# A change to a kernel

A Trainium2 kernel in raw Bass. Each change is traced through the code before it is run; then its result is given, and at the end why.

## The inputs

From the reference program:

~~~python
kernel_name = 'mk_metaformer_d2_conv_nchw256_r4_7bec02'
~~~

The reference program's inputs, by name, type and shape:

~~~text
x: float32 [16, 64, 16, 16]
L0_conv_w_qkv: float32 [768, 64]
L0_conv_w_out: float32 [64, 256]
L0_conv_b_out: float32 [64]
L0_ffn_W_gat: float32 [64, 16]
L0_ffn_att_src: float32 [4, 4]
L0_ffn_att_dst: float32 [4, 4]
L0_ffn_b_gat: float32 [16]
L0_ffn_ln_gamma: float32 [16]
L0_ffn_ln_beta: float32 [16]
L0_ffn_W1: float32 [4, 64, 128]
L0_ffn_b1: float32 [4, 128]
L0_ffn_W2: float32 [4, 128, 64]
L0_ffn_b2: float32 [4, 64]
L0_ffn_edge_index: int32 [2, 262144]
L1_conv_W_qkv: float32 [384, 64]
L1_conv_W_out: float32 [64, 128]
L1_conv_b_out: float32 [64]
L1_conv_g_norm: float32 [64]
L1_conv_g_out: float32 [64]
L1_ffn_Wg: float32 [64, 8]
L1_ffn_bg: float32 [8]
L1_ffn_W1: float32 [8, 64, 256]
L1_ffn_b1: float32 [8, 256]
L1_ffn_W2: float32 [8, 256, 64]
L1_ffn_b2: float32 [8, 64]
~~~

## The kernel

This version passes the check below. Parts that the changes do not touch are left out, as marked.

~~~python
import math
from contextlib import ExitStack
import concourse.bass as bass
from concourse import mybir
F32 = mybir.dt.float32
BF16 = mybir.dt.bfloat16
F16 = mybir.dt.float16
FP8 = mybir.dt.float8e4
I32 = mybir.dt.int32
ALU = mybir.AluOpType
ACT = mybir.ActivationFunctionType
X = mybir.AxisListType.X
RMAX = bass.bass_isa.ReduceOp.max
P = 128
B, C, HW = 16, 64, 256
NODES = B * HW
NT = NODES // P
QT = 8
NQ = NT // QT
# ... lines 20 to 23 left out
NE1, HID1 = 8, 256
NH1 = HID1 // P
RING = 12
# ... lines 27 to 41 left out
NPART = 3
# ... lines 43 to 46 left out
FV = F0 + HEADS
# ... lines 48 to 83 left out
def metaformer(nc, ins, table_s, table_d, out):
    (x, w_qkv0, w_out0, b_out0, W_gat, att_src, att_dst, b_gat, ln_gamma, ln_beta, W1_0, b1_0, W2_0, b2_0,
     edges, w_qkv1, w_out1, b_out1, g_norm, g_out, Wg, bg, W1_1, b1_1, W2_1, b2_1) = ins
    with ExitStack() as ctx:
# ... lines 88 to 90 left out
        def sem(name):
            if name not in sems:
                sems[name] = ctx.enter_context(nc.semaphore(name))
            return sems[name]
        PS = ctx.enter_context(nc.psum_tensor("PS", [P, 8, 512], F32))
# ... lines 96 to 111 left out
        mhalf = sb("mhalf", [P, QT])
        bst = sb("bst", [P, NT, 6])
# ... lines 114 to 119 left out
        b1r1 = sb("b1r1", [NE1 * NH1, P])
        wkvT0 = sb("wkvT0", [P, 512])
        wqkvT1 = sb("wqkvT1", [P, 384])
        cols = sb("cols", [P, 3 * C + NE0 + NE1 * NH1])
# ... lines 124 to 132 left out
        b2x3 = sb("b2x3", [3 * NE1, C])
        b2s = sb("b2s", [C + 3 * NE1, 3, C], BF16)
# ... lines 135 to 137 left out
        wg = sb("wg", [P, NE1])
        bgb = sb("bgb", [P, NE1])
# ... lines 140 to 143 left out
        xt = sb("xt", [P, NT, C])
        xn = sb("xn", [P, NT, C])
        sq = sb("sq", [P, NT, C])
        num = sb("num", [P, 2, NT, FV])
        red = sb("red", [P, 8, NT])
        xq = sb("xq", [P, NODES // 2])
# ... lines 150 to 153 left out
        oute = sb("oute", [P, NT, NE0, C])
# ... lines 155 to 157 left out
        ekt = big[:, 2048:4096].rearrange("p (a t n) -> p a t n", a=2, t=QT)
# ... lines 159 to 169 left out
        pairs = sq[:, :, :].rearrange("p t c -> p (t c)")[:, 0:2 * P].rearrange("p (k n) -> p k n", k=2)
        acc_s = big[0:FM, 0:NV]
        rings = [big[:, 512 * k:512 * (k + 1)] for k in range(8)] + [wide[:, 4096 + 512 * k:4096 + 512 * (k + 1)]
                                                                     for k in range(RING - 8)]
        words = wide[:, NT * NE0 * C - 4 * HC:].bitcast(I32).rearrange("p (k n) -> p k n", k=4)
        ob = big[:, 4096:6144]
        gT = wide[0:C + 3 * NE1, 6144:7168].bitcast(BF16)
# ... lines 177 to 182 left out
        w1_1 = keys[:, 0:NE1 * HID1]
        w2_1 = big2[:, :].rearrange("p (e k n) -> p e k n", e=NE1, k=NH1)
# ... lines 185 to 200 left out
        tab_s = sb("tab_s", [P, NT, FS])
        tab_d = sb("tab_d", [P, NT, FD])
# ... lines 203 to 222 left out
        parts = msg[:, :].rearrange("p (a j k f) -> p a j k f", a=2, k=NPART, f=FV)
        bounds = msg[:, 0:4 * GC].bitcast(I32).rearrange("p (a c) -> p a c", a=2)
        pick = msg[0:C + 3 * NE1, 0:NE1 * P].rearrange("p (e n) -> p e n", e=NE1)
        gparts = msg[:, NE1 * P:NE1 * P + NT * 3 * NE1].rearrange("p (t a e) -> p t a e", t=NT, a=3)
        nod = sb("nod", [P, 6, NT, HEADS])
        dres = nod[:, 5, :, :].rearrange("p (t u) h -> p t u h", u=2)
        sc = iota_v[:, :].bitcast(F32).rearrange("p (k t e) -> p k t e", k=4, t=NT)
        rows_d = nc.dram_tensor("rows_dram", (GC, P), BF16, kind="Internal").ap()
        deal_d = nc.dram_tensor("deal_dram", ((CC + 1) * 2 * P,), F32, kind="Internal").ap()
        hid0 = xn[:, 0:XT0 * NE0 // C, :].rearrange("p t c -> p (t c)").rearrange("p (e n) -> p e n", e=NE0)
        block = ctx.enter_context(nc.Block())
        def hidden_bank(m):
            return PS[:, (0, 1, 2, 7)[m % 4], :]
# ... lines 236 to 242 stand in the diff
            return PS[:, (0, 1, 4, 5)[u % 4], :]
        def qe(u):
            return big[:, 4096 + 512 * (u % 4):4096 + 512 * (u % 4 + 1)].rearrange("p (k d) -> p k d", d=HEAD_DIM)
        def half_rows(h):
            return slice(C * h, C * (h + 1))
        def rounds_before(stage):
            return NQ * ("ln3r", "ln4").index(stage)
        def chunks_before(stage):
            return NQ * ("ln0", "ln1", "ln2").index(stage)
        def units_before(L):
            return 2 * NQ if L == "c1" else 0
# ... lines 254 to 259 stand in the diff
        def bc(ap, axis, n):
            a = ap.unsqueeze(axis)
            shape = list(a.shape)
            shape[axis] = n
            return a.broadcast_to(shape)
        def one_hot_of(n, j):
            a, b = SPANS[EB * n + j]
            at = (n % 2) * half + j * SPAN_MAX
            return one_v[:, at:at + b - a]
        def row_turned(k):
# ... lines 270 to 275 left out
        def row(v, n=P):
            return v.unsqueeze(0).broadcast_to([n, v.shape[0]])
        @block.sync
        def _(sp):
            ei = edges.rearrange("a (p n) -> p a n", p=P)
            for h in range(2):
                sp.dma_start(xq[half_rows(h), :].rearrange("c (b n) -> c b n", b=B),
# ... lines 283 to 311 left out
            for dst, src in (
                (b2x3[0:NE1, :], b2_1), (b2x3[NE1:2 * NE1, :], b2_1), (b2x3[2 * NE1:, :], b2_1),
                (wg[0:C, :], Wg), (wg[C:P, :], Wg), (bgb[:, :], row(bg)),
# ... lines 315 to 345 left out
            sp.dma_start(last[:, :], table_s[NODES - 1:NODES, :].broadcast_to([P, FS])).then_inc(sem("last_in"), 16)
# ... lines 347 to 356 left out
            for tile in (pick, b2s):
                sp.dma_start(tile[gate_rows(1), :, :], tile[gate_rows(0), :, :]).then_inc(sem("spread_rows_in"), 16)
            sp.wait_ge(sem("sums_read"), 1)
            for h in range(2):
                sp.dma_start(w1_1[C * h:C * (h + 1), :].rearrange("p (e n) -> p e n", e=NE1),
# ... lines 362 to 364 left out
            for p in range(4):
                sp.wait_ge(sem("y_made"), p + 1)
# ... lines 367 to 372 left out
        def _(pool):
# ... lines 374 to 401 left out
            def split_weights():
# ... lines 403 to 407 left out
                def split(src, n, parts, r0, r1):
# ... lines 409 to 422 left out
            def inverse_roots(stage, scale, eps):
                for q in range(NQ):
# ... lines 425 to 427 left out
                    nc.gpsimd.tensor_tensor(r, var, mhalf[:, 0:QT], ALU.pow).then_inc(sem("ln_rstd"), 1)
# ... lines 429 to 469 left out
            nc.gpsimd.memset(pick[gate_rows(0), :, :], 0.0).then_inc(sem("pick_steps"), 1)
# ... lines 471 to 480 left out
        def _(act):
# ... lines 482 to 491 left out
            def last_quarter(stage):
                act.wait_ge(sem(f"{stage}_root"), 1)
                for t in range(QT * (NQ - 1), NT):
                    ins = nc.scalar.activation(xn[:, t, :], xt[:, t, :], ACT.Identity, scale=red[:, 3, t:t + 1],
                                               bias=red[:, 6, t:t + 1])
# ... lines 497 to 499 left out
            nc.scalar.copy(wkvT0[:, :], PS[:, 4, :]).then_inc(sem("weights_made"), 1)
            nc.scalar.copy(wqkvT1[:, :], PS[:, 5, 0:384]).then_inc(sem("weights_made"), 1)
            nc.scalar.copy(cols[:, 0:3 * C], PS[:, 6, 0:3 * C]).then_inc(sem("weights_made"), 1)
            nc.scalar.copy(cols[:, 3 * C:], PS[:, 6, 3 * C:3 * C + NE0 + NE1 * NH1]).then_inc(sem("weights_made"), 1)
            def channel_major(stage, scale=None):
                for k in range(NQ):
                    act.wait_ge(sem("cm_turned"), chunks_before(stage) + k + 1)
                    src = PS[:, 6 + k % 2, :]
                    dst = xq[:, 512 * k:512 * (k + 1)]
                    if scale is None:
                        ins = nc.scalar.copy(dst, src)
# ... lines 511 to 513 left out
            def pixel_softmax(L, G, yscale=1.0):
                N = NQ * G
                for u in range(N + 1):
                    v = u - 1
                    if u >= 1:
# ... lines 519 to 521 left out
                        nc.scalar.copy(ekt[:, v % 2, 4:8, :], PS[:, 5, :].rearrange("p (t n) -> p t n", n=P))\
                            .then_inc(sem("att_ekt_a"), 1)
                    if u < N:
                        q, g = u // G, u % G
# ... lines 526 to 528 left out
                        for b in range(QB):
                            nc.scalar.activation(ek[:, u % 2, HW * b:HW * (b + 1)].rearrange("p (a n) -> p a n", a=2),
                                                 PS[:, 2 * (u % 2):2 * (u % 2) + 2, P * b:P * (b + 1)],
                                                 ACT.Exp, bias=nmx[:, u, b:b + 1],
                                                 accum_out=ksum[:, g, QB * q + b:QB * q + b + 1])\
                                .then_inc(sem("att_kexp"), 1)
                    if u >= 1:
                        q, g = v // G, v % G
# ... lines 537 to 546 left out
            for k, (a, b) in enumerate(KT):
                nc.scalar.copy(dealt[0:b - a, k, :].rearrange("p (a n) -> p a n", a=2),
                               bc(PS[0:b - a, 5, P * k:P * (k + 1)], 1, 2)).then_inc(sem("keys_copied"), 1)
            for h in range(2):
                act.wait_ge(sem("c0_mmade"), h + 1)
                nc.scalar.copy(MT[:, 8 * h:8 * (h + 1), :], PS[:, 6 + h, :].rearrange("p (b n) -> p b n", n=C))\
                    .then_inc(sem("c0_mt"), 1)
            act.wait_ge(sem("keys_turned"), 2)
            nc.scalar.copy(mixed, PS[:, 5, 0:CC]).then_inc(sem("keys_copied"), 1)
            def row_copy(k):
                a, b = SLABS[k]
                act.wait_ge(sem("row_turned"), k + 1)
                nc.scalar.copy(rowT[0:b - a, k, :], row_turned(k)).then_inc(sem("row_copied"), 1)
# ... lines 560 to 564 left out
            for k in range(2):
                nc.scalar.copy(tab_s.rearrange("p (i h) f -> p h i f", h=2)[:, k, :, :], scores[k][:, :, 0:FS]).then_inc(sem("tab_s_made"), 1)
            for k in range(2):
                nc.scalar.copy(tab_d.rearrange("p (i h) f -> p h i f", h=2)[:, k, :, 0:HEADS], scores[k][:, :, FS:W24])\
                    .then_inc(sem("tab_d_made"), 1)
            row_copy(0)
            def edge_exps(i, b):
                act.wait_ge(sem("edge_scores"), i + 1)
                act.wait_ge(sem("const0"), 4)
                nc.scalar.activation(exps[:, b, :, :], es[:, 2, :, :], ACT.Exp).then_inc(sem("edge_exps"), 1)
            def message_part(i, b, k):
                act.wait_ge(sem("values_made" if k == 0 else "first_rests"), i + 1)
                nc.scalar.copy(parts[:, b, :, k, :], vrest[:, :, :] if k else val[:, b, :, :]).then_inc(sem(f"part{k}"), 1)
# ... lines 578 to 581 left out
            def expert_out(m):
                act.wait_ge(sem("o0_made"), m + 1)
                nc.scalar.copy(wide[:, NE0 * C * m:NE0 * C * (m + 1)],
                               PS[:, 6 + m % 2, 0:NE0 * C]).then_inc(sem("oute_made"), 1)
            def count_copy(k, dst, src):
                act.wait_ge(sem("counts"), k + 1)
                nc.scalar.copy(dst, src).then_inc(sem("counts_copied"), 1)
# ... lines 589 to 600 left out
            for n in range(NBLK):
# ... lines 602 to 612 left out
                if n in (3, 5):
                    k = (n - 3) // 2
                    act.wait_ge(sem("node_scores"), k + 1)
                    nc.scalar.activation(nod[:, 2 + k, :, :], nod[:, k, :, :], ACT.Exp).then_inc(sem("node_exps"), 1)
# ... lines 617 to 629 left out
            nc.scalar.copy(acc_s[:, 0:NV // 2], PS[0:FM, 0:2, :].rearrange("p a n -> p (a n)")).then_inc(sem("acc_a"), 1)
            act.wait_ge(sem("gate_in0"), 1)
            nc.scalar.activation(sc[:, 2, :, 0:NE0], sc[:, 1, :, 0:NE0], ACT.Exp).then_inc(sem("gate_exp0"), 1)
            last_quarter("ln2")
            channel_major("ln2", gn1[:, 0:1])
            for u in range(8 + 1):
                if u < 8:
                    act.wait_ge(sem("q_shifted"), u + 1)
                    nc.scalar.activation(qe(u), qe(u), ACT.Exp).then_inc(sem("q_exp"), 1)
                if u >= 1:
                    act.wait_ge(sem("q_turned"), u)
                    nc.scalar.copy(qc[:, 512 * (u - 1):512 * u], PS[:, 2 + (u - 1) % 2, :]).then_inc(sem("qc_made"), 1)
            pixel_softmax("c1", 1, gn1[:, 0:1])
            squares("ln3r")
            squares("ln4")
            for q in range(NQ):
                act.wait_ge(sem("xq_turned"), q + 1)
                nc.scalar.copy(xq[:, 512 * q:512 * (q + 1)], PS[:, 5 + q % 3, :]).then_inc(sem("xq_made"), 1)
            def hidden_gelu(m):
                act.wait_ge(sem("h1_made"), m + 1)
                if m >= RING:
                    act.wait_ge(sem("h1_used"), (m - RING) // 4 * 4 + 4)
# ... lines 652 to 672 stand in the diff
            pe.wait_ge(sem("ident_made"), 1)
            pe.wait_ge(sem("x_in"), 32)
            for q in range(NQ):
                if q >= 2:
                    pe.wait_ge(sem("xt_made"), q - 1)
                for i in range(QT // 2):
                    ins = tr(PS[:, q % 2, P * i:P * (i + 1)], xq[:, 512 * q + P * i:512 * q + P * (i + 1)], ident[:, :])
                ins.then_inc(sem("xt_turned"), 1)
            pe.wait_ge(sem("conv_weights_in"), 160)
            for g in range(4):
                ins = tr(PS[:, 4, P * g:P * (g + 1)], wkv0[:, g, :, :].rearrange("p k c -> p (k c)"), ident[:, :])
            ins.then_inc(sem("weights_turned"), 1)
            for g in range(3):
                ins = tr(PS[:, 5, P * g:P * (g + 1)], wqkv1[:, g, :, :].rearrange("p k c -> p (k c)"), ident[:, :])
            ins.then_inc(sem("weights_turned"), 1)
            for g in range(2):
                tr(PS[:, 6, C * g:C * (g + 1)], wo0[:, P * g:P * (g + 1)], ident[0:C, 0:C])
            tr(PS[:, 6, 2 * C:3 * C], wo1[:, :], ident[0:C, 0:C])
            tr(PS[:, 6, 3 * C:3 * C + NE0], b1r0[:, :], ident[0:NE0, 0:NE0])
            n1 = NE1 * NH1
            tr(PS[:, 6, 3 * C + NE0:3 * C + NE0 + n1], b1r1[:, :], ident[0:n1, 0:n1]).then_inc(sem("weights_turned"), 1)
            def channel_major(stage, first):
                for k in range(NQ):
                    if k < NQ - 1:
# ... lines 697 to 701 left out
                    elif k == 0:
                        first()
                    for i in range(4):
                        t = QT * k + 2 * i
                        ins = tr(PS[:, 6 + k % 2, P * i:P * (i + 1)], xn[:, t:t + 2, :].rearrange("p a c -> p (a c)"),
                                 ident[:, :])
                    ins.then_inc(sem("cm_turned"), 1)
            def keys_of(L, G, wk, stage, u):
                q, g = u // G, u % G
# ... lines 711 to 713 left out
                for h in range(2):
                    r = half_rows(h)
                    ins = mm(PS[:, 2 * (u % 2) + h, :], wk(g)[r, :], xq[r, 512 * q:512 * (q + 1)],
                             start=True, stop=True)
                ins.then_inc(sem("att_kmade"), 1)
            def context_of(L, G, u):
                q, g = u // G, u % G
# ... lines 721 to 723 left out
                for i in range(QT):
                    ins = tr(PS[:, 4 + i // 4, P * (i % 4):P * (i % 4 + 1)], ek[:, u % 2, P * i:P * (i + 1)], ident[:, :])
# ... lines 726 to 730 left out
                for j in range(QB // 2):
                    for s in range(2):
                        for h in range(2):
                            i = 2 * (2 * j + h) + s
                            ins = mm(PS[half_rows(h), 6, P * j:P * (j + 1)], xn[:, QT * q + i, :], ekt[:, u % 2, i, :],
                                     start=(s == 0), stop=(s == 1), skip_group_check=True)
                ins.then_inc(sem("att_ymade"), 1)
            def attention(L, G, wk, wv, wo, stage, after=lambda u: None):
                N = NQ * G
                for u in range(N + 3):
                    if u < N:
                        keys_of(L, G, wk, stage, u)
                    if 1 <= u <= N:
                        context_of(L, G, u - 1)
                    if 2 <= u <= N + 1:
                        q, g = (u - 2) // G, (u - 2) % G
# ... lines 747 to 749 left out
                        mm(PS[:, 7, :], wv(g), Ys[L == "c1"][:, g, QB * q:QB * (q + 1), :].rearrange("c b n -> c (b n)"),
                           start=True, stop=True).then_inc(sem("att_cmade"), 1)
                    if u >= 3:
                        q, g = (u - 3) // G, (u - 3) % G
                        pe.wait_ge(sem("att_ctx"), units_before(L) + u - 2)
                        if u > N:
                            pe.wait_ge(sem("att_t"), units_before(L) + u - 3)
                        for b in range(QB):
                            ins = mm(PS[:, 4, C * b:C * (b + 1)], ctxT[:, g, QB * q + b, :], wo[:, g, :],
# ... lines 759 to 764 left out
            def keys_dealt(u):
                if u == 8:
                    pe.wait_ge(sem("top_found"), CC // TOP)
                    for k, (a, b) in enumerate(KT):
                        ins = tr(PS[0:b - a, 5, P * k:P * (k + 1)], keys[:, a:b], ident[:, :])
# ... lines 770 to 774 left out
            for h in range(2):
                for g in range(2):
                    for k in range(2):
                        ins = mm(PS[half_rows(k), 6 + h, :], wq0[:, g, :],
# ... lines 779 to 783 left out
            for k, (a, b) in enumerate(KT):
                ins = tr(PS[:, 5, a:b], dealt_in[0:b - a, k, :], ident[0:b - a, 0:b - a])
# ... lines 786 to 788 left out
            for k in range(NQ // 2):
                for h in range(2):
                    mm(PS[:, 2 * k + h, :].rearrange("p (t c) -> p t c", c=C), ones[:, :], bc(b2bias[:, NE0 * C:], 1, QT),
                       start=True, stop=False, skip_group_check=True)
                for i in range(QT):
                    b = QT * k + i
                    for h in range(2):
                        r = half_rows(h)
                        ins = mm(PS[:, 2 * k + h, C * i:C * (i + 1)], xq[r, P * b:P * (b + 1)], MT[r, b, :],
                                 start=False, stop=True, skip_group_check=True)
                ins.then_inc(sem("c0_out"), 1)
            def row_turn(k):
                a, b = SLABS[k]
                pe.wait_ge(sem("rows_ready"), k + 1)
                tr(row_turned(k), rowb[:, a:b], ident_b[:, :]).then_inc(sem("row_turned"), 1)
            channel_major("ln1", lambda: None)
            pe.wait_ge(sem("cm_xc"), chunks_before("ln1") + NQ)
            pe.wait_ge(sem("wgat_made"), 2)
            W24 = FS + HEADS
            for t in range(NT):
                i, r = t // 2, half_rows(t % 2)
                ins = mm(PS[:, t % 2, W24 * i:W24 * (i + 1)], xq[r, P * i:P * (i + 1)], wgat[r, :],
# ... lines 811 to 843 left out
            def histogram(c):
                pe.wait_ge(sem("planes_made"), 32 * (c + 1))
                for q in range(HC // 2):
                    ins = mm(count_acc, codes[:, 0, q, :], codes[:, 1, q, :],
                             start=False, stop=False, skip_group_check=True)
                if c == NHC - 1:
                    ins = mm(count_acc, zeros[:, 0:P], zeros[:, 0:P], start=False, stop=True)
                ins.then_inc(sem("counts" if c == NHC - 1 else "planes_used"), 1)
            def hidden0(k):
# ... lines 853 to 855 left out
                elif g >= 1:
                    pe.wait_ge(sem("oute_made"), OT * g)
                for h in range(2):
                    r, n = half_rows(h), XT0 // 2
                    ins = mm(PS[:, 6 + h, 0:n], w1_0[r, e, :], xq[r, n * g:n * (g + 1)], start=True, stop=True)
                ins.then_inc(sem("h0_made"), 1)
            def second0(m):
# ... lines 863 to 867 left out
                mm(o, ones[:, :], b2bias[:, 0:NE0 * C], start=True, stop=False, skip_group_check=True)
                at = XT0 // 2 * (i % 2) + P * (i // 2)
                for e in range(NE0):
                    ins = mm(o[:, C * e:C * (e + 1)], hid0[:, e, at:at + P], w2_0[:, e, :],
# ... lines 872 to 886 left out
            for k in range(4):
                mm(PS[0:FM, k, :], zeros[:, 0:FM], zeros[:, :], start=True, stop=False)
            mm(count_acc, zeros[:, 0:P], zeros[:, 0:P], start=True, stop=False)
# ... lines 890 to 899 left out
            for n in range(NBLK):
# ... lines 901 to 910 left out
                if n == NHC:
                    pe.wait_ge(sem("counts_copied"), 1)
                    mm(count_turned, pairs[:, 0, :], digit_row[:, :, :].rearrange("p a n -> p (a n)"),
                       start=True, stop=True).then_inc(sem("counts"), 1)
                if n == NHC + 1:
                    pe.wait_ge(sem("counts_copied"), 2)
                    by_digit = pairs[:, 1, :].rearrange("p (a t u) -> p a u t", a=2, u=2)
                    for u in range(2):
                        for a in range(2):
                            ins = mm(count_nodes[C * u:C * (u + 1), :], digit_row[:, a, :], by_digit[:, a, u, :],
# ... lines 921 to 932 left out
            for k in range(4):
                ins = mm(PS[0:FM, k, :], zeros[:, 0:FM], zeros[:, :], start=False, stop=True)
# ... lines 935 to 938 left out
            for j in range(NVT):
                ins = mm(PS[:, 4 + j // 8, FU * (j % 8):FU * (j % 8 + 1)], acc_s[:, P * j:P * (j + 1)], fold[:, :],
# ... lines 941 to 943 left out
            for q in range(NQ):
                pe.wait_ge(sem("oute_gated"), q + 1)
                for e in range(NE0):
                    ins = mm(PS[:, q, :].rearrange("p (t c) -> p t c", c=C), ident[:, :],
                             oute[:, QT * q:QT * (q + 1), e, :], start=(e == 0), stop=(e == NE0 - 1))
                ins.then_inc(sem("oute_summed"), 1)
            channel_major("ln2", lambda: None)
            for w in range(NQ + 1):
                if w < NQ:
# ... lines 953 to 955 left out
                    for i in range(4):
                        for h in range(2):
                            r, t = half_rows(h), 4 * w + i
                            ins = mm(queries(2 * w + h)[:, P * i:P * (i + 1)], xq[r, P * t:P * (t + 1)], wqkvT1[r, 0:P],
# ... lines 960 to 962 left out
                if w >= 1:
                    for v in (2 * w - 2, 2 * w - 1):
# ... lines 965 to 967 left out
                        for i in range(4):
                            ins = tr(PS[:, 2 + v % 2, P * i:P * (i + 1)],
# ... lines 970 to 972 left out
            def output1(q):
                pe.wait_ge(sem("att_t"), units_before("c1") + q + 1)
                pe.wait_ge(sem("att_kexp"), QB * units_before("c1") + QB * NQ)
                for i in range(QT):
                    t = QT * q + i
                    at = 512 * (2 * q + i % 2) + P * (i // 2)
                    ins = mm(PS[:, q, C * i:C * (i + 1)], qc[:, at:at + P], T[:, 0, t // 2, :], start=True, stop=True)
                ins.then_inc(sem("c1_out"), 1)
            attention("c1", 1, lambda g: wqkvT1[:, P:2 * P], lambda g: wqkvT1[0:C, 2 * P:3 * P], woT1, "ln2",
                      after=lambda u: output1(u - NQ) if u >= NQ else None)
            output1(NQ - 1)
            for q in range(NQ + 1):
                if q < NQ:
                    pe.wait_ge(sem("ln4_xn"), q + 1)
                    for i in range(4):
                        t = QT * q + 2 * i
                        ins = tr(PS[:, 5 + q % 3, P * i:P * (i + 1)], xn[:, t:t + 2, :].rearrange("p a c -> p (a c)"),
                                 ident[:, :])
                    ins.then_inc(sem("xq_turned"), 1)
                if q >= 1:
                    pe.wait_ge(sem("xq_made"), q)
                    for t in range(QT * (q - 1), QT * q):
# ... lines 995 to 1001 stand in the diff
                if m >= 4:
                    pe.wait_ge(sem("h1_gelu"), m - 3)
                r = slice(C * (n % 2), C * (n % 2 + 1))
                mm(hidden_bank(m), w1_1[r, P * k:P * (k + 1)], xq[r, 512 * (n // 2):512 * (n // 2 + 1)],
                   start=True, stop=True).then_inc(sem("h1_made"), 1)
            def spread(G):
                if G >= 1:
                    pe.wait_ge(sem("h1_gated"), 4 * G)
                for h in range(2):
                    n, k = tokens_chunk(4 * G + h)
                    pe.wait_ge(sem("gT_made"), n // 2 + 1)
# ... lines 1013 to 1019 stand in the diff
                    for h in range(2):
                        mm(PS[C * h:C * (h + 1), 5 + p % 2, P * i:P * (i + 1)], xt[:, QT * p + 2 * i + h, :], ident[:, :],
                           start=(i == 0), stop=False, skip_group_check=True)
                for j in range(3):
                    for h in range(2):
                        n = 2 * p + h
                        mm(PS[C * h:C * (h + 1), 5 + p % 2, :], b2s[gate_rows(h), j, :], gates_of(n),
                           start=False, stop=False, skip_group_check=True)
            def second1(m):
                n, k = tokens_chunk(m)
                p, h = n // 2, n % 2
# ... lines 1031 to 1041 stand in the diff
                             gparts[:, QT * k + i, :, :].rearrange("p a e -> p (a e)"), ident_b[:, :])
# ... lines 1043 to 1051 stand in the diff
                pe.wait_ge(sem("h1_gated"), 4 * G + 4)
                if 4 * G + 4 < M1:
                    spread(G + 1)
                for m in range(4 * G, 4 * G + 4):
# ... lines 1056 to 1063 stand in the diff
            steps = [0]
            def then(ins):
                steps[0] += 1
                ins.then_inc(sem("dve_steps"), 1)
                dve.wait_ge(sem("dve_steps"), steps[0])
            for g in range(4):
                s = slice(32 * g, 32 * g + 32)
                if g == 0:
                    then(V.memset(blocks[:, :], 0.0))
                ins = V.memset(blocks[s, s], 1.0)
# ... lines 1074 to 1115 left out
            def keep_spans(a, b):
                s, above, below = srt[:, a:b], dec[:, 0, a:b], dec[:, 1, a:b]
                then(V.tensor_tensor(above, s, bounds[:, 0, a:b], ALU.is_gt))
# ... lines 1119 to 1121 left out
                V.tensor_tensor(far[:, a:b], s, keys[:, a:b], ALU.subtract).then_inc(sem("far_made"), 1)
            def decode(k0, a, b):
                k, kept = dec[:, 0, a:b], dec[:, 1, a:b]
                ki, w, u = deci[:, 0, a:b], deci[:, 1, a:b], deci[:, 2, a:b]
                yield V.tensor_scalar(kept, k0, 0.5, None, ALU.is_gt)
                yield V.tensor_scalar(ki, k0, -1.0, 0.0, ALU.add, ALU.max)
                yield V.tensor_scalar(w, ki, P - 1, 5, ALU.bitwise_and, ALU.logical_shift_left)
                yield V.tensor_scalar(u, ki, 7, NT - 1, ALU.logical_shift_right, ALU.bitwise_and)
# ... lines 1130 to 1135 left out
                yield V.tensor_scalar(side[:, a:b, 0], u, 0.5, None, ALU.is_lt)
# ... lines 1137 to 1153 left out
            def sums(q, src, stage):
                T8 = slice(QT * q, QT * (q + 1))
                then(V.tensor_reduce(red[:, 0, T8], src[:, T8, :], X, ALU.add))
                then(V.tensor_scalar(red[:, 1, T8], red[:, 0, T8], -1.0 / C, None, ALU.mult))
                V.tensor_tensor(xn[:, T8, :], src[:, T8, :], bc(red[:, 1, T8], 2, C), ALU.add)\
                    .then_inc(sem("ln_centred"), 1)
            def scaled(q, stage, signal):
                T8 = slice(QT * q, QT * (q + 1))
                dve.wait_ge(sem("ln_rstd"), rounds_before(stage) + q + 1)
                V.tensor_tensor(xn[:, T8, :], xn[:, T8, :], bc(red[:, 3, T8], 2, C), ALU.mult)\
                    .then_inc(sem(signal), 1)
            def layer_norm(stage, ready, after=None):
                for q in range(NQ):
                    ready(q)
                    sums(q, xt, stage)
                for q in range(NQ):
# ... lines 1170 to 1179 left out
            def norm_of_tiles(stage, ready, scale, eps):
                for q in range(NQ):
                    ready(q)
                    for t in range(QT * q, QT * (q + 1)):
                        ins = V.bn_stats(bst[:, t, :], xt[:, t, :])
                then(ins)
                odd, less, var, r, h, tmp, bias = (red[:, k, :] for k in range(7))
                V.tensor_tensor(less, bst[:, :, 1], bst[:, :, 4], ALU.add)
                V.tensor_tensor(var, bst[:, :, 2], bst[:, :, 5], ALU.add)
                then(V.tensor_tensor(odd, bst[:, :, 1], bst[:, :, 4], ALU.subtract))
# ... lines 1190 to 1193 left out
                inverse_root(var, r, h, tmp)
                V.tensor_tensor(bias, less, r, ALU.mult).then_inc(sem(f"{stage}_root"), 1)
                for q in range(NQ - 1):
                    T8 = slice(QT * q, QT * (q + 1))
                    then(V.tensor_tensor(xn[:, T8, :], xt[:, T8, :], bc(less[:, T8], 2, C), ALU.add))
                    V.tensor_tensor(xn[:, T8, :], xn[:, T8, :], bc(r[:, T8], 2, C), ALU.mult)\
# ... lines 1200 to 1203 left out
            fold_hi = sq[:, :, :].rearrange("p t c -> p (t c)")[:, 0:EC // 2]
            def edge_keys(k):
                if k == 0:
                    V.tensor_scalar(live, src_i, float(NODES - 1) - 0.5, None, ALU.is_lt)
                    then(V.tensor_scalar(key2, dst_i, NV - 0.5, -float((NODES - 1) * NODES), ALU.is_gt, ALU.mult))
                elif k == 1:
                    then(V.scalar_tensor_tensor(out=rows, in0=dst_i, scalar=float(2 * NODES), in1=key2, op0=ALU.mult,
                                                op1=ALU.add))
                elif k == 2:
# ... lines 1213 to 1223 left out
            def pixel_attention(L, G, between=lambda u, late: None):
                N = NQ * G
                for u in range(N + 3):
# ... lines 1227 to 1246 left out
                    if u >= 3:
# ... lines 1248 to 1255 left out
                        V.tensor_tensor(T[:, g, QB * q:QB * (q + 1), :],
                                        PS[:, 4, 0:QB * C].rearrange("p (b n) -> p b n", n=C),
                                        bc(r, 2, C), ALU.mult).then_inc(sem("att_t"), 1)
# ... lines 1259 to 1347 left out
            def scores(r, ad, guard, done):
# ... lines 1349 to 1351 left out
                V.tensor_tensor(e3, e2, guard, ALU.subtract).then_inc(sem("edge_scores"), 1)
            def values(i, r, b, sides, done):
# ... lines 1354 to 1356 left out
                V.tensor_tensor(v[:, :, :, 0:F0].rearrange("p j u (h e) -> p j u h e", e=NE0),
                                bc(gs[:, r, :, HEADS:FS].rearrange("p j (h e) -> p j h e", e=NE0), 2, 2),
                                bc(v[:, :, :, F0:FV], 4, NE0), ALU.mult).then_inc(sem("values_made"), 1)
# ... lines 1360 to 1364 left out
            def second_rest(i, b):
                dve.wait_ge(sem("first_rests"), i + 1)
                dve.wait_ge(sem("part1"), i + 1)
                V.tensor_tensor(parts[:, b, :, 2, :], vrest[:, :, :], parts[:, b, :, 1, :], ALU.subtract)\
                    .then_inc(sem("st_made"), 1)
            def digit_planes(c):
# ... lines 1371 to 1377 left out
                for k in range(4):
                    V.tensor_tensor(words[:, k, :], ones_i[:, :].broadcast_to([P, HC]), words[:, k, :],
# ... lines 1380 to 1390 left out
            def node_scores(k):
                if k:
                    dve.wait_ge(sem("last_in"), 16)
                a = tab_s[:, :, 0:HEADS] if k == 0 else bc(last[:, 0:HEADS], 1, NT)
# ... lines 1395 to 1408 left out
            then(V.tensor_tensor(nod[:, 4, :, :], tab_d[:, :, 0:HEADS], bc(gmax[:, 1, :], 1, NT), ALU.add))
# ... lines 1410 to 1413 left out
            for n in range(NBLK):
# ... lines 1415 to 1435 left out
                if n == NHC:
                    dve.wait_ge(sem("far_made"), 2)
                    V.tensor_reduce(flagf[:, 0:1], keys[:, GC:2 * GC + CC + EC], X, ALU.max).then_inc(sem("rest_max"), 1)
            dve.wait_ge(sem("rest_all"), 1)
            V.tensor_scalar(flagi[:, :], flagf[:, 1:2], 0.5, None, ALU.is_gt).then_inc(sem("flag_made"), 1)
# ... lines 1441 to 1479 left out
            then(V.scalar_tensor_tensor(out=nod[:, 3, :, :], in0=nod[:, 3, :, :], scalar=0.25, in1=bc(cnt[:, :], 2, HEADS),
# ... lines 1481 to 1490 left out
            then(V.tensor_tensor(by_head(num[:, 1, :, 0:F0]), by_head(h_self), bc(nod[:, 2, :, :], 3, NE0), ALU.mult))
            then(V.tensor_tensor(num[:, 0, :, 0:F0], num[:, 0, :, 0:F0], num[:, 1, :, 0:F0], ALU.add))
            then(V.tensor_tensor(by_head(num[:, 1, :, 0:F0]), by_head(bc(h_last, 1, NT)), bc(nod[:, 3, :, :], 3, NE0),
# ... lines 1494 to 1498 left out
            then(V.reciprocal(nod[:, 4, :, :], num[:, 0, :, F0:FV]))
            then(V.tensor_tensor(by_head(num[:, 0, :, 0:F0]), by_head(num[:, 0, :, 0:F0]), bc(nod[:, 4, :, :], 3, NE0),
                                 ALU.mult))
            agg = num[:, 0, :, 0:F0]
            tmp = num[:, 1, :, 0:F0]
            then(V.tensor_tensor(agg, agg, bc(gat_rows[:, 0, :], 1, NT), ALU.add))
            then(V.tensor_reduce(red[:, 0, :], agg, X, ALU.add))
            then(V.tensor_scalar(red[:, 1, :], red[:, 0, :], -1.0 / F0, None, ALU.mult))
            then(V.tensor_tensor(agg, agg, bc(red[:, 1, :], 2, F0), ALU.add))
            then(V.tensor_tensor(tmp, agg, agg, ALU.mult))
            then(V.tensor_reduce(red[:, 0, :], tmp, X, ALU.add))
            then(V.tensor_scalar(red[:, 2, :], red[:, 0, :], 1.0 / F0, LN_EPS, ALU.mult, ALU.add))
            inverse_root(red[:, 2, :], red[:, 3, :], red[:, 4, :], red[:, 5, :])
            then(V.tensor_tensor(agg, agg, bc(red[:, 3, :], 2, F0), ALU.mult))
            then(V.tensor_tensor(agg, agg, bc(gat_rows[:, 1, :], 1, NT), ALU.mult))
# ... lines 1514 to 1520 stand in the diff
                    sj = s[:, :, j:j + 1]
                    ins = V.tensor_tensor(over[:, :, 0:j + 1, j], sj.broadcast_to([P, NT, j + 1]), s[:, :, 0:j + 1],
                                          ALU.is_gt)
                    if j + 1 < N:
                        ins = V.tensor_tensor(over[:, :, j + 1:, j], sj.broadcast_to([P, NT, N - 1 - j]),
                                              s[:, :, j + 1:], ALU.is_ge)
                then(ins)
                then(V.tensor_reduce(sc[:, 3, :, 0:N], over, X, ALU.add))
                then(V.tensor_reduce(red[:, 4, :], s, X, ALU.max))
                V.tensor_tensor(sc[:, 1, :, 0:N], s, bc(red[:, 4, :], 2, N), ALU.subtract).then_inc(sem(f"gate_in{n}"), 1)
                dve.wait_ge(sem(f"gate_exp{n}"), 1)
                then(V.scalar_tensor_tensor(out=sc[:, 2, :, 0:N], in0=sc[:, 3, :, 0:N], scalar=1.5,
                                            in1=sc[:, 2, :, 0:N], op0=ALU.is_lt, op1=ALU.mult))
                then(V.tensor_reduce(red[:, 5, :], sc[:, 2, :, 0:N], X, ALU.add))
# ... lines 1535 to 1546 stand in the diff
            for q in range(NQ):
                T8 = slice(QT * q, QT * (q + 1))
                V.tensor_tensor(oute[:, T8, :, :], oute[:, T8, :, :], bc(sc[:, 3, T8, 0:NE0], 3, C), ALU.mult)\
                    .then_inc(sem("oute_gated"), 1)
            def add_experts(q):
                T8 = slice(QT * q, QT * (q + 1))
                dve.wait_ge(sem("oute_summed"), q + 1)
                then(V.tensor_tensor(xt[:, T8, :], xt[:, T8, :], PS[:, q, :].rearrange("p (t c) -> p t c", c=C), ALU.add))
            dve.wait_ge(sem("layer1_weights_in"), 160)
            then(V.tensor_scalar(gn1[:, :], gn1[:, :], float(C) ** 0.5, None, ALU.mult))
            then(V.tensor_scalar(go1[:, :], go1[:, :], float(C) ** 0.5, None, ALU.mult))
            norm_of_tiles("ln2", add_experts, 1.0 + RMS_EPS / C, RMS_EPS * LN_C_EPS)
            for u in range(8 + 1):
                if u < 8:
# ... lines 1561 to 1564 left out
                    top = red[:, 4, 16 * (u % 2):16 * (u % 2) + 16]
                    then(V.tensor_reduce(top, src, X, ALU.max))
                    V.tensor_tensor(qe(u), src, bc(top, 2, HEAD_DIM), ALU.subtract).then_inc(sem("q_shifted"), 1)
                if u >= 1:
                    dve.wait_ge(sem("q_exp"), u)
                    then(V.tensor_reduce(red[:, 5, 0:16], qe(u - 1), X, ALU.add))
                    then(V.reciprocal(red[:, 6, 0:16], red[:, 5, 0:16]))
                    V.tensor_tensor(qe(u - 1), qe(u - 1), bc(red[:, 6, 0:16], 2, HEAD_DIM), ALU.mult)\
                        .then_inc(sem("q_soft"), 1)
            pixel_attention("c1", 1)
            for q in range(NQ):
                dve.wait_ge(sem("c1_out"), q + 1)
                T8 = slice(QT * q, QT * (q + 1))
                V.tensor_tensor(xn[:, T8, :], PS[:, q, :].rearrange("p (t c) -> p t c", c=C),
                                bc(bo1[:, :], 1, QT), ALU.add).then_inc(sem("ln_centred"), 1)
            def add_attention1(q):
                scaled(q, "ln3r", "z_scaled")
                dve.wait_ge(sem("z_scaled"), q + 1)
                T8 = slice(QT * q, QT * (q + 1))
# ... lines 1584 to 1599 stand in the diff
            for m in range(8 * NE1 * NH1):
                dve.wait_ge(sem("h1_gelu"), m + 1)
# ... lines 1602 to 1609 stand in the diff
            lambda: V.scalar_tensor_tensor(out=tmp, in0=tmp, scalar=SLOPE, in1=tmp, op0=ALU.mult, op1=ALU.max),
            lambda: V.tensor_tensor(dst, tmp, guard, ALU.subtract))
_INS = ['x', 'L0_conv_w_qkv', 'L0_conv_w_out', 'L0_conv_b_out', 'L0_ffn_W_gat', 'L0_ffn_att_src', 'L0_ffn_att_dst',
        'L0_ffn_b_gat', 'L0_ffn_ln_gamma', 'L0_ffn_ln_beta', 'L0_ffn_W1', 'L0_ffn_b1', 'L0_ffn_W2', 'L0_ffn_b2',
        'L0_ffn_edge_index', 'L1_conv_W_qkv', 'L1_conv_W_out', 'L1_conv_b_out', 'L1_conv_g_norm', 'L1_conv_g_out',
        'L1_ffn_Wg', 'L1_ffn_bg', 'L1_ffn_W1', 'L1_ffn_b1', 'L1_ffn_W2', 'L1_ffn_b2']
def kernel(**inputs):
    import numpy as _np
    import concourse.bacc as _bacc
    from concourse.bass_utils import run_bass_kernel_spmd as _run
# ... lines 1620 to 1631 left out
~~~

## The check

Each version is built for the chip and then run in the instruction-level simulator with its race detector on. The run must end, and the outputs must be finite and agree with the reference within bounds. A version can fail by a data race, a semaphore race, a deadlock, NaN or inf, wrong values, a read of memory that it has not written, or a refusal by the build. The simulator fills memory that was never written with NaN and refuses most reads of bytes that still belong to an earlier tile.

## Change 1, to the kernel above

~~~diff
--- before.py
+++ after.py
@@ -236,7 +236,7 @@
         def gate_rows(h):
             return slice(C * h, C * h + 3 * NE1)
         def gates_turned(k, h):
-            return PS[gate_rows(h), 6, 0:P * QT // 4].bitcast(BF16)
+            return PS[gate_rows(h), (6, 6, 5, 6)[k], 0:P * QT // 4].bitcast(BF16)
         def gates_of(n):
             return gT[gate_rows(n % 2), 512 * (n // 2):512 * (n // 2 + 1)]
         def queries(u):
@@ -254,6 +254,7 @@
         def ffn0_half(n):
             s = n + 3
             return (s // 2, s % 2) if s < 2 * G0 else (None, None)
+        PAIR = 4 * NE1
         def tokens_chunk(m):
             p, e, j, h = m // (2 * NE1 * NH1), m % (2 * NE1 * NH1) // (2 * NH1), m % (2 * NH1) // 2, m % 2
             return 2 * p + h, NH1 * e + j
@@ -652,21 +653,25 @@
                 n, k = tokens_chunk(m)
                 nc.scalar.activation(rings[m % RING], hidden_bank(m), ACT.Gelu,
                                      bias=b1c1[:, k:k + 1]).then_inc(sem("h1_gelu"), 1)
-            for m in range(RING):
-                hidden_gelu(m)
-                if m == 1:
-                    act.wait_ge(sem("gate_in1"), 1)
-                    nc.scalar.activation(sc[:, 2, :, :], sc[:, 1, :, :], ACT.Exp).then_inc(sem("gate_exp1"), 1)
+            def gate_exp(q):
+                act.wait_ge(sem("gate_in1"), q + 1)
+                T8 = slice(QT * q, QT * (q + 1))
+                nc.scalar.activation(sc[:, 2, T8, :], sc[:, 1, T8, :], ACT.Exp).then_inc(sem("gate_exp1"), 1)
             def turned_gates(k):
                 act.wait_ge(sem("g_turned"), k + 1)
                 for h in range(2):
                     ins = nc.scalar.copy(gT[gate_rows(h), 512 * k:512 * (k + 1)], gates_turned(k, h))
                 ins.then_inc(sem("gT_made"), 1)
-            turned_gates(0)
-            for m in range(RING, 8 * NE1 * NH1):
+            gate_exp(0)
+            for m in range(8 * NE1 * NH1):
                 hidden_gelu(m)
-                if m - RING in (3, 7, 11):
-                    turned_gates((m - RING + 1) // 4)
+                if m == 3:
+                    turned_gates(0)
+                p, i = m // PAIR, m % PAIR
+                if i == 20 and p + 1 < NQ:
+                    gate_exp(p + 1)
+                if m >= PAIR and i == 3:
+                    turned_gates(p)
         @block.tensor
         def _(pe):
             mm, tr = nc.tensor.matmul, nc.tensor.transpose
@@ -995,7 +1000,7 @@
                         r, i = slice(C * (t % 2), C * (t % 2 + 1)), t // 2
                         ins = mm(PS[:, 3 + t % 2, NE1 * i:NE1 * (i + 1)], xq[r, P * i:P * (i + 1)], wg[r, :],
                                  start=True, stop=True)
-            ins.then_inc(sem("logits_made"), 1)
+                    ins.then_inc(sem("logits_made"), 1)
             pe.wait_ge(sem("experts1_in"), 48)
             def hidden1(m):
                 n, k = tokens_chunk(m)
@@ -1013,7 +1018,7 @@
                     mm(PS[:, 3 + h, :], pick[gate_rows(h), k // NH1, :], gates_of(n), start=True, stop=True)\
                         .then_inc(sem("g_spread"), 1)
             def pair_bias(p):
-                pe.wait_ge(sem("gT_made"), 4 if p >= 1 else 1)
+                pe.wait_ge(sem("gT_made"), p + 1)
                 if p >= 2:
                     pe.wait_ge(sem("y_made"), p - 1)
                 for i in range(4):
@@ -1031,11 +1036,10 @@
                 mm(PS[C * h:C * (h + 1), 5 + p % 2, :], w2_1[:, k // NH1, k % NH1, :], rings[m % RING],
                    start=False, stop=(k == NE1 * NH1 - 1), skip_group_check=True).then_inc(sem("h1_used"), 1)
             M1 = 8 * NE1 * NH1
-            for m in range(RING):
-                hidden1(m)
             def turn_gates(k):
-                if k >= 1:
-                    pe.wait_ge(sem("gT_made"), k)
+                pe.wait_ge(sem("gates1"), k + 1)
+                if k >= 2:
+                    pe.wait_ge(sem("y_made"), k - 1)
                 for i in range(QT):
                     h = i % 2
                     ins = tr(gates_turned(k, h)[:, P * (i // 2):P * (i // 2 + 1)],
@@ -1043,9 +1047,13 @@
                 ins.then_inc(sem("g_turned"), 1)
             pe.wait_ge(sem("ident_b_made"), 1)
             pe.wait_ge(sem("spread_rows_in"), 32)
-            pe.wait_ge(sem("gates1"), 1)
-            turn_gates(0)
-            spread(0)
+            for m in range(RING):
+                if m == 4:
+                    turn_gates(0)
+                elif m == 6:
+                    pe.wait_ge(sem("logits_read"), NQ)
+                    spread(0)
+                hidden1(m)
             for G in range(M1 // 4):
                 if G % (NE1) == 0:
                     pair_bias(G // NE1)
@@ -1056,8 +1064,8 @@
                     second1(m)
                 for m in range(4 * G + RING, min(4 * G + RING + 4, M1)):
                     hidden1(m)
-                if G < 3:
-                    turn_gates(G + 1)
+                if G % NE1 == 5 and G // NE1 + 1 < NQ:
+                    turn_gates(G // NE1 + 1)
         @block.vector
         def _(dve):
             V = nc.vector
@@ -1514,7 +1522,7 @@
             then(V.tensor_tensor(agg, agg, bc(gat_rows[:, 2, :], 1, NT), ALU.add))
             then(V.tensor_reduce(sc[:, 0, :, 0:NE0], agg.rearrange("p t (h e) -> p t e h", e=NE0), X, ALU.add))
             then(V.tensor_scalar(sc[:, 0, :, 0:NE0], sc[:, 0, :, 0:NE0], 1.0 / HEADS, None, ALU.mult))
-            def gates(n, N, tmp, parts=False):
+            def gates(n, N, tmp):
                 s = sc[:, 0, :, 0:N]
                 over = tmp.rearrange("p (t e j) -> p t e j", e=N, j=N)
                 for j in range(N):
@@ -1535,12 +1543,6 @@
                 then(V.reciprocal(red[:, 6, :], red[:, 5, :]))
                 g = sc[:, 3, :, 0:N]
                 then(V.tensor_tensor(g, sc[:, 2, :, 0:N], bc(red[:, 6, :], 2, N), ALU.mult))
-                if parts:
-                    then(V.tensor_copy(gparts[:, :, 0, :], g))
-                    then(V.tensor_tensor(sc[:, 1, :, :], g, gparts[:, :, 0, :], ALU.subtract))
-                    then(V.tensor_copy(gparts[:, :, 1, :], sc[:, 1, :, :]))
-                    V.tensor_tensor(gparts[:, :, 2, :], sc[:, 1, :, :], gparts[:, :, 1, :], ALU.subtract)\
-                        .then_inc(sem("gates1"), 1)
             gate_tmp = num[:, :, :, :].rearrange("p a t f -> p (a t f)")
             gates(0, NE0, gate_tmp[:, 0:512])
             dve.wait_ge(sem("oute_made"), NT)
@@ -1584,16 +1586,60 @@
                 then(V.tensor_tensor(sq[:, T8, :], xn[:, T8, :], bc(go1[:, :], 1, QT), ALU.mult))
                 then(V.tensor_tensor(xt[:, T8, :], xt[:, T8, :], sq[:, T8, :], ALU.add))
             layer_norm("ln4", add_attention1)
-            dve.wait_ge(sem("logits_made"), 1)
-            by_parity = sc[:, 0, :, :].rearrange("p (i h) e -> p h i e", h=2)
-            for h in range(2):
-                ins = V.tensor_tensor(by_parity[:, h, :, :],
-                                      PS[:, 3 + h, 0:NE1 * NT // 2].rearrange("p (i e) -> p i e", e=NE1),
-                                      bc(bgb[:, :], 1, NT // 2), ALU.add)
-                if h == 0:
+            def logits_in(q):
+                dve.wait_ge(sem("logits_made"), q + 1)
+                i4 = slice(4 * q, 4 * (q + 1))
+                by_parity = sc[:, 0, :, :].rearrange("p (i h) e -> p h i e", h=2)
+                for h in range(2):
+                    ins = V.tensor_tensor(by_parity[:, h, i4, :],
+                                          PS[:, 3 + h, 0:NE1 * NT // 2].rearrange("p (i e) -> p i e", e=NE1)[:, i4, :],
+                                          bc(bgb[:, :], 1, NT // NQ // 2), ALU.add)
+                    if h == 0:
+                        then(ins)
+                ins.then_inc(sem("logits_read"), 1)
+                dve.wait_ge(sem("logits_read"), q + 1)
+            def over(q):
+                return sq[:, QT * q:QT * (q + 1), :].rearrange("p t (e j) -> p t e j", j=NE1)
+            def rank_column(q, j):
+                s = sc[:, 0, QT * q:QT * (q + 1), :]
+                sj = s[:, :, j:j + 1]
+                ins = V.tensor_tensor(over(q)[:, :, 0:j + 1, j], sj.broadcast_to([P, QT, j + 1]), s[:, :, 0:j + 1],
+                                      ALU.is_gt)
+                if j + 1 < NE1:
+                    ins = V.tensor_tensor(over(q)[:, :, j + 1:, j], sj.broadcast_to([P, QT, NE1 - 1 - j]),
+                                          s[:, :, j + 1:], ALU.is_ge)
+                if j == NE1 - 1:
                     then(ins)
-            then(ins)
-            gates(1, NE1, sq[:, :, :].rearrange("p t c -> p (t c)"), parts=True)
+            def gate_input(q):
+                T8 = slice(QT * q, QT * (q + 1))
+                s = sc[:, 0, T8, :]
+                then(V.tensor_reduce(sc[:, 3, T8, :], over(q), X, ALU.add))
+                then(V.tensor_reduce(red[:, 4, T8], s, X, ALU.max))
+                V.tensor_tensor(sc[:, 1, T8, :], s, bc(red[:, 4, T8], 2, NE1), ALU.subtract)\
+                    .then_inc(sem("gate_in1"), 1)
+            def gate_weights(q):
+                T8 = slice(QT * q, QT * (q + 1))
+                dve.wait_ge(sem("gate_exp1"), q + 1)
+                then(V.scalar_tensor_tensor(out=sc[:, 2, T8, :], in0=sc[:, 3, T8, :], scalar=1.5, in1=sc[:, 2, T8, :],
+                                            op0=ALU.is_lt, op1=ALU.mult))
+                then(V.tensor_reduce(red[:, 5, T8], sc[:, 2, T8, :], X, ALU.add))
+                then(V.reciprocal(red[:, 6, T8], red[:, 5, T8]))
+                then(V.tensor_tensor(sc[:, 3, T8, :], sc[:, 2, T8, :], bc(red[:, 6, T8], 2, NE1), ALU.mult))
+            def gate_parts(q):
+                T8 = slice(QT * q, QT * (q + 1))
+                g, rest = sc[:, 3, T8, :], sc[:, 1, T8, :]
+                then(V.tensor_copy(gparts[:, T8, 0, :], g))
+                then(V.tensor_tensor(rest, g, gparts[:, T8, 0, :], ALU.subtract))
+                then(V.tensor_copy(gparts[:, T8, 1, :], rest))
+                V.tensor_tensor(gparts[:, T8, 2, :], rest, gparts[:, T8, 1, :], ALU.subtract).then_inc(sem("gates1"), 1)
+            logits_in(0)
+            for j in range(NE1):
+                rank_column(0, j)
+            gate_input(0)
+            gate_weights(0)
+            gate_parts(0)
+            for q in range(1, NQ):
+                logits_in(q)
             def last_sum(p):
                 dve.wait_ge(sem("h1_used"), 4 * NE1 * (p + 1))
                 V.tensor_copy(ob[:, 512 * p:512 * (p + 1)], PS[:, 5 + p % 2, :]).then_inc(sem("y_made"), 1)
@@ -1602,8 +1648,18 @@
                 dve.wait_ge(sem("g_spread"), 2 * (m // 4) + m % 2 + 1)
                 h = rings[m % RING]
                 V.tensor_tensor(h, h, PS[:, 3 + m % 2, :], ALU.mult).then_inc(sem("h1_gated"), 1)
-                if m >= 4 * NE1 and m % (4 * NE1) == 12:
-                    last_sum(m // (4 * NE1) - 1)
+                p, i = m // PAIR, m % PAIR
+                if p >= 1 and i == 12:
+                    last_sum(p - 1)
+                if p + 1 < NQ:
+                    if i < NE1:
+                        rank_column(p + 1, i)
+                    elif i == NE1:
+                        gate_input(p + 1)
+                    elif i == 22:
+                        gate_weights(p + 1)
+                    elif i == 23:
+                        gate_parts(p + 1)
             last_sum(3)
 def leaky_steps(V, dst, tmp, a, b, guard):
     return (lambda: V.tensor_tensor(tmp, a, b, ALU.add),
~~~

### Trace

1. Hunks in order.
- `gates_turned(k, h)`: bank 6 becomes `(6, 6, 5, 6)[k]`.
- `PAIR = 4 * NE1` = 32.
- ScalarE: `gate_exp(q)` per quarter (`gate_in1`, `gate_exp1`, `sc[:, 1]`, `sc[:, 2]`); `turned_gates(0)` at m = 3, `turned_gates(p)` at m = 35, 67, 99.
- TensorE: `logits_made` now rises once per quarter (banks 3, 4).
- `pair_bias(p)` waits `gT_made >= p + 1` (banks 5, 6).
- `turn_gates(k)` drops the `gT_made` wait, gains `gates1 >= k + 1` and `y_made >= k - 1`.
- The first `RING` `hidden1` calls are mixed with `turn_gates(0)` at m = 4 and `spread(0)` at m = 6, behind `logits_read >= NQ`.
- `turn_gates(k)` for k = 1, 2, 3 moves to G = 5, 13, 21.
- VectorE: `gates` loses `parts`; new `logits_in`, `rank_column`, `gate_input`, `gate_weights`, `gate_parts`, new semaphore `logits_read`; quarters 1 to 3 are spread through the gating loop.

2. Constants. NODES = 16 × 256 = 4096, NT = 32, NQ = 4, NH1 = 2, M1 = 128, so p = m // 32 runs 0 to 3. No buffer is added, so there is no space sum.

3. Banks 3 and 4, writer. The logits matmuls are `mm(PS[:, 3 + t % 2, NE1 * i:NE1 * (i + 1)], ...)` with t in `range(QT * (q - 1), QT * q)`. Loop trip q = 1 writes columns 0 to 31 of banks 3 and 4, q = 2 columns 32 to 63, q = 3 columns 64 to 95, q = 4 columns 96 to 127. All use `PS[:, ...]`, so all 128 partitions. The increment of `logits_made` is now indented under `if q >= 1`, giving values 1, 2, 3, 4 after those trips. Before the change it fired once, after trip 4.

4. Banks 3 and 4, reader. `logits_in(0)` runs `dve.wait_ge(sem("logits_made"), 1)` and then reads `PS[:, 3 + h, ...][:, i4, :]` with `i4 = slice(0, 4)`: columns 0 to 31 of bank 3, then of bank 4. The bytes themselves are written and ordered by that wait. The broadcast `NT // NQ // 2` = 4 matches `i4`, and each add has one PSUM input, which is legal.

5. Question: does anything keep TensorE's later logit writes off banks 3 and 4 while VectorE reads them? After the increment to 1, TensorE does trip q = 2: `pe.wait_ge(sem("ln4_xn"), 3)`, transposes into bank 5 + 2 % 3 = 7, `pe.wait_ge(sem("xq_made"), 2)`, then matmuls into banks 3 and 4, columns 32 to 63. `ln4_xn` is waited on for the `xn` of `layer_norm("ln4", ...)`, which precedes `logits_in(0)` on VectorE, so it says nothing about the reads. `xq_made` comes from ScalarE copies that wait only on `xq_turned`. The only TensorE wait on `logits_read` is at m = 6 of the `hidden1` loop, after all four trips. In the other direction VectorE waits only for value 1. So the read of quarter 0 and the matmuls of trips 2, 3 and 4 have no order either way.

6. Does the disjoint column range close it? The Trainium skill, page "PSUM — Partial Sum Buffer", states that two engines on one bank and quadrant at once collide even at different addresses, and that guarding must go by bank and quadrant. Both sides cover all four quadrants of bank 3 and of bank 4. `logits_in(0)` follows the end of `layer_norm("ln4")` directly, when trip 4 (needing `ln4_xn >= 4` at trip 3 and `xq_made >= 4`) is still ahead of TensorE, so real overlap is likely too. This is an unordered TensorE write against a VectorE read on one bank. `logits_in(1)` and `logits_in(2)` are likewise unordered with trip 4, since they wait for values 2 and 3 and no intervening wait implies it: `gate_exp(0)` on ScalarE follows the `xq` copies but not the last matmuls.

7. `spread(0)` overwrites banks 3 and 4. It follows `pe.wait_ge(sem("logits_read"), NQ)`, and `logits_read` reaches 4 on the last read of `logits_in(3)`; each h = 0 read is closed by `then(ins)`. That overwrite is ordered.

8. Start of the pipeline, deadlock? ScalarE: `gate_exp(0)` needs `gate_in1 >= 1`, which needs only `logits_made >= 1`. Gelus 0 to 3 need `hidden1(0..3)`, which have no gelu wait. `turn_gates(0)` needs `gates1 >= 1`, given after `gate_exp1 >= 1`. `turned_gates(0)` then raises `gT_made` to 1. `hidden1(4)` needs `h1_gelu >= 1`, `spread(0)` needs `gT_made >= 1`. Every wait is fed.

9. Middle trips. `gate_input(1)` runs at m = 8, `gate_exp(1)` after gelu 20, `gate_weights(1)` at m = 22, `gate_parts(1)` at m = 23. Gelu 20 needs `h1_used >= 12` (G = 2), which needs gating up to m = 11. `turn_gates(1)` at the end of G = 5 needs `gates1 >= 2`, from m = 23, which G = 5 already awaited through `h1_gated >= 24`. `turned_gates(1)` follows gelu 35; `hidden1(35)` is issued in G = 5. `spread(8)` at G = 7 needs `gT_made >= 2`: met. `turn_gates(2)` at G = 13 needs `y_made >= 1`, from `last_sum(0)` at m = 44; `turn_gates(3)` at G = 21 needs `y_made >= 2`, from m = 76. No cycle appears.

10. Banks of `gates_turned`. Pair p accumulates in bank 5 + p % 2. k = 1 at G = 5 uses bank 6 while pair 0 holds bank 5; the copy out of k = 0 is covered by `gT_made >= 1` in `spread(0)`. k = 2 at G = 13 uses bank 5 while pair 1 holds 6, after `y_made >= 1`. k = 3 at G = 21 uses bank 6 while pair 2 holds 5, after `y_made >= 2`. `pair_bias(p)` writes banks 6, 5, 6 for p = 1, 2, 3 only after `gT_made >= p + 1`, the copy out of that same bank. `turn_gates(0)` follows `xq_made >= 4`, which frees bank 6 from the `xq` copies.

11. SBUF on VectorE. `over(q)` writes `sq[:, T8, :]`, 64 = 8 × 8 columns per tile, the same bytes the old `gates(1, ...)` used. `rank_column` ends with `then(ins)` at j = 7 before the reduce. `rest` overwrites `sc[:, 1, T8]` after `gate_exp1 >= q + 1`. `gparts` quarter k is read after `gates1 >= k + 1`. The lines of `layer_norm` after the sums are left out.

12. Weighing. Steps 7 to 11 close on printed waits. Steps 5 and 6 do not: the first new VectorE read of banks 3 and 4 is unordered with TensorE's later logit matmuls on every schedule, and it comes before any other changed work. A pass would need the detector to judge by bytes only, as the columns are disjoint. The forecast is a data race in the form of a PSUM bank conflict on banks 3 and 4.

Verdict before the run: it fails with a data race (chance of passing: 17 in 100).

### Result

The version failed with a data race.

~~~text
PsumBankConflict: PSUM bank conflict (core 0): DVE READ(PS) and the earlier PE WRITE(PS) both use PSUM bank 3, partitions 0-31, and nothing orders them: the earlier instruction is PE instruction #2502 and engine DVE is only synchronized with PE instructions through #2491.
Prior Instruction I-5398 :  PE Matmult out=[dt.float32@PS_set+1592:[[4096, 128], [1, 8]]] in=[dt.float32@wg_set:[[8, 64], [1, 8]], dt.float32@xq_set+896:[[2048, 64], [1, 128]]] start_tensor_calc=True stop_tensor_calc=True tile_size=(64, 128) tile_position=(0, 0) 
Current Instruction I-8544 : DVE TensorTensor wait:S[logits_made]>=1 out=[dt.float32@iota_v_set:[[1024, 128], [16, 4], [1, 8]]] in=[dt.float32@PS_set+1536:[[4096, 128], [1, 32]], dt.float32@bgb_set:[[8, 128], [0, 4], [1, 8]]] op=AluOpType.add  update:S[dve_steps]++1
~~~

## Trying a fix

Steps 5 and 6 found it. DVE instruction I-8544, the add of `logits_in(0)` behind `logits_made` >= 1, reads bank 3 unordered with PE matmul #2502 (I-5398), a later logit write; DVE is synchronized only through #2491. The read must wait until all four quarters of logits are written.

~~~diff
--- before.py
+++ after.py
@@ -1588,5 +1588,5 @@
             layer_norm("ln4", add_attention1)
             def logits_in(q):
-                dve.wait_ge(sem("logits_made"), q + 1)
+                dve.wait_ge(sem("logits_made"), NQ)
                 i4 = slice(4 * q, 4 * (q + 1))
                 by_parity = sc[:, 0, :, :].rearrange("p (i h) e -> p h i e", h=2)
~~~

`logits_made` reaches NQ = 4 only on the last logit matmul, so every read of banks 3 and 4 follows every logit write, and `spread(0)` still waits for `logits_read` >= 4. The fourth increment needs only `ln4_xn` and `xq_made`, both fed before any gate, so no cycle arises. The quarter-wise gates stay. The remaining risk is a fault in the later gate pipeline that the first message hid; its printed waits close. Chance of passing: 88 in 100.

The patched version passed the check.

The pass confirms that `logits_in` waiting for `logits_made` at `NQ` orders the reads of banks 3 and 4 after every logit matmul, and that no hidden fault failed the check; the patched version was not run on a chip. It cures the fault. It gives up quarter 0's logit read and ranking under trips 2 to 4. The read need not be the side that waits: another place, untried, is a TensorE wait on `logits_read` in each later trip, between its transposes and its logit matmuls. Before the transposes of trip 3 a wait for `logits_read` >= 2 would deadlock: `logits_in(1)` follows `gate_weights(0)`, which needs `gate_exp(0)`, and that follows the last `xq` copy, which needs those transposes. That `ln4_xn` is fed rests on left-out lines of `layer_norm`.

## Why change 1 failed

The rule that decides the case comes from the message and from the Trainium skill, "PSUM — Partial Sum Buffer": two engines on one bank and quadrant must be ordered even at disjoint columns. By that page an overlap on a chip raises `PSUM_COLLISION` and can corrupt the read (not run). In the passing kernel the single increment after all four trips protected these banks.

The trace in hindsight. The forecast of the trace was right, and by the real cause. Steps 5 and 6 decided it. The message settles step 12's doubt: for two engines in PSUM the detector judges by bank and quadrant, not by bytes only. Step 6's second fault, `logits_in(1)` and `logits_in(2)` against trip 4, was not reported; the patched version lacks it, as each of its reads waits for `NQ`. `logits_in(1)`, which waits for value 2, was unordered with the matmuls of trip 3 as well. In step 9, `h1_gated >= 24` covers the gating of m = 23 but not `gate_parts(1)`, which comes after that increment; the wait of `turn_gates(1)` on `gates1` is what orders it. Step 5's reading of `ln4_xn` rested on left-out lines of `layer_norm`.

To carry over. When one completion increment over a group of matmuls is split per chunk so that a reader starts early, check whether the later chunks write the same PSUM bank and quadrant as the early read. Disjoint columns do not help; the chunks need separate banks, separate quadrants of a bank, or a wait on either side.
